# First version of a raw-semaphore DLRM tower: embedding gather, three CIN layers with DRAM-staged row replication, and a three-layer MLP over eight batch groups

A Trainium2 kernel in raw Bass, reviewed for correctness before it was run.

## The reference

~~~python
import numpy as np
import jax
import jax.numpy as jnp
def _softmax(x, axis=-1):
    return jax.nn.softmax(x, axis=axis)
def _gelu(x):
    return jax.nn.gelu(x, approximate=True)
def _silu(x):
    return jax.nn.silu(x)
def _sigmoid(x):
    return jax.nn.sigmoid(x)
def _layernorm(x, axis=-1, eps=1e-05):
    m = jnp.mean(x, axis=axis, keepdims=True)
    v = jnp.var(x, axis=axis, keepdims=True)
    return (x - m) / jnp.sqrt(v + eps)
def _scatter_add(tgt, idx, src, axis=0):
    return tgt.at[idx].add(src)
def _segment_sum(src, seg, n):
    return jax.ops.segment_sum(src, seg, n)
kernel_name = 'mk_dlrm_tower_d1_rec_r8_184d38'
def setup_inputs(seed: int=0):
    np.random.seed(seed)
    _w = jnp.asarray
    def _rec_inputs():
        import jax
        import jax.numpy as jnp
        _tk = jax.random.key(seed)
        dense_ctx = jax.random.normal(jax.random.fold_in(_tk, 190), (1024, 16), jnp.float32)
        ids = jnp.stack([jax.random.randint(jax.random.fold_in(_tk, 200 + f), (1024,), 0, v, jnp.int32) for f, v in enumerate([1000, 1000, 1250, 125000, 1000, 125000, 12500, 1250, 125000, 1000, 1250, 12500, 12500, 125000, 12500, 12500, 1250, 1250, 1000, 1250, 12500, 12500, 1250, 12500, 1250, 1000, 1000, 125000, 125000, 125000, 1000, 12500, 125000, 12500, 1250, 125000, 12500, 125000, 1250])], axis=1)
        tbl_0 = 0.05 * jax.random.normal(jax.random.fold_in(_tk, 500 + 0), (1000, 16), jnp.float32)
        tbl_1 = 0.05 * jax.random.normal(jax.random.fold_in(_tk, 500 + 1), (1000, 16), jnp.float32)
        tbl_2 = 0.05 * jax.random.normal(jax.random.fold_in(_tk, 500 + 2), (1250, 16), jnp.float32)
        tbl_3 = 0.05 * jax.random.normal(jax.random.fold_in(_tk, 500 + 3), (125000, 16), jnp.float32)
        tbl_4 = 0.05 * jax.random.normal(jax.random.fold_in(_tk, 500 + 4), (1000, 16), jnp.float32)
        tbl_5 = 0.05 * jax.random.normal(jax.random.fold_in(_tk, 500 + 5), (125000, 16), jnp.float32)
        tbl_6 = 0.05 * jax.random.normal(jax.random.fold_in(_tk, 500 + 6), (12500, 16), jnp.float32)
        tbl_7 = 0.05 * jax.random.normal(jax.random.fold_in(_tk, 500 + 7), (1250, 16), jnp.float32)
        tbl_8 = 0.05 * jax.random.normal(jax.random.fold_in(_tk, 500 + 8), (125000, 16), jnp.float32)
        tbl_9 = 0.05 * jax.random.normal(jax.random.fold_in(_tk, 500 + 9), (1000, 16), jnp.float32)
        tbl_10 = 0.05 * jax.random.normal(jax.random.fold_in(_tk, 500 + 10), (1250, 16), jnp.float32)
        tbl_11 = 0.05 * jax.random.normal(jax.random.fold_in(_tk, 500 + 11), (12500, 16), jnp.float32)
        tbl_12 = 0.05 * jax.random.normal(jax.random.fold_in(_tk, 500 + 12), (12500, 16), jnp.float32)
        tbl_13 = 0.05 * jax.random.normal(jax.random.fold_in(_tk, 500 + 13), (125000, 16), jnp.float32)
        tbl_14 = 0.05 * jax.random.normal(jax.random.fold_in(_tk, 500 + 14), (12500, 16), jnp.float32)
        tbl_15 = 0.05 * jax.random.normal(jax.random.fold_in(_tk, 500 + 15), (12500, 16), jnp.float32)
        tbl_16 = 0.05 * jax.random.normal(jax.random.fold_in(_tk, 500 + 16), (1250, 16), jnp.float32)
        tbl_17 = 0.05 * jax.random.normal(jax.random.fold_in(_tk, 500 + 17), (1250, 16), jnp.float32)
        tbl_18 = 0.05 * jax.random.normal(jax.random.fold_in(_tk, 500 + 18), (1000, 16), jnp.float32)
        tbl_19 = 0.05 * jax.random.normal(jax.random.fold_in(_tk, 500 + 19), (1250, 16), jnp.float32)
        tbl_20 = 0.05 * jax.random.normal(jax.random.fold_in(_tk, 500 + 20), (12500, 16), jnp.float32)
        tbl_21 = 0.05 * jax.random.normal(jax.random.fold_in(_tk, 500 + 21), (12500, 16), jnp.float32)
        tbl_22 = 0.05 * jax.random.normal(jax.random.fold_in(_tk, 500 + 22), (1250, 16), jnp.float32)
        tbl_23 = 0.05 * jax.random.normal(jax.random.fold_in(_tk, 500 + 23), (12500, 16), jnp.float32)
        tbl_24 = 0.05 * jax.random.normal(jax.random.fold_in(_tk, 500 + 24), (1250, 16), jnp.float32)
        tbl_25 = 0.05 * jax.random.normal(jax.random.fold_in(_tk, 500 + 25), (1000, 16), jnp.float32)
        tbl_26 = 0.05 * jax.random.normal(jax.random.fold_in(_tk, 500 + 26), (1000, 16), jnp.float32)
        tbl_27 = 0.05 * jax.random.normal(jax.random.fold_in(_tk, 500 + 27), (125000, 16), jnp.float32)
        tbl_28 = 0.05 * jax.random.normal(jax.random.fold_in(_tk, 500 + 28), (125000, 16), jnp.float32)
        tbl_29 = 0.05 * jax.random.normal(jax.random.fold_in(_tk, 500 + 29), (125000, 16), jnp.float32)
        tbl_30 = 0.05 * jax.random.normal(jax.random.fold_in(_tk, 500 + 30), (1000, 16), jnp.float32)
        tbl_31 = 0.05 * jax.random.normal(jax.random.fold_in(_tk, 500 + 31), (12500, 16), jnp.float32)
        tbl_32 = 0.05 * jax.random.normal(jax.random.fold_in(_tk, 500 + 32), (125000, 16), jnp.float32)
        tbl_33 = 0.05 * jax.random.normal(jax.random.fold_in(_tk, 500 + 33), (12500, 16), jnp.float32)
        tbl_34 = 0.05 * jax.random.normal(jax.random.fold_in(_tk, 500 + 34), (1250, 16), jnp.float32)
        tbl_35 = 0.05 * jax.random.normal(jax.random.fold_in(_tk, 500 + 35), (125000, 16), jnp.float32)
        tbl_36 = 0.05 * jax.random.normal(jax.random.fold_in(_tk, 500 + 36), (12500, 16), jnp.float32)
        tbl_37 = 0.05 * jax.random.normal(jax.random.fold_in(_tk, 500 + 37), (125000, 16), jnp.float32)
        tbl_38 = 0.05 * jax.random.normal(jax.random.fold_in(_tk, 500 + 38), (1250, 16), jnp.float32)
        _rk = jax.random.fold_in(_tk, 7)
        W_top1 = 0.0606339 * jax.random.normal(jax.random.fold_in(_tk, 801), (272, 512), jnp.float32)
        W_top2 = 0.0441942 * jax.random.normal(jax.random.fold_in(_tk, 802), (512, 256), jnp.float32)
        W_top3 = 0.0625 * jax.random.normal(jax.random.fold_in(_tk, 803), (256, 1), jnp.float32)
        b_top1 = jnp.zeros((512,), jnp.float32)
        b_top2 = jnp.zeros((256,), jnp.float32)
        return (dense_ctx, ids, tbl_0, tbl_1, tbl_2, tbl_3, tbl_4, tbl_5, tbl_6, tbl_7, tbl_8, tbl_9, tbl_10, tbl_11, tbl_12, tbl_13, tbl_14, tbl_15, tbl_16, tbl_17, tbl_18, tbl_19, tbl_20, tbl_21, tbl_22, tbl_23, tbl_24, tbl_25, tbl_26, tbl_27, tbl_28, tbl_29, tbl_30, tbl_31, tbl_32, tbl_33, tbl_34, tbl_35, tbl_36, tbl_37, tbl_38, W_top1, b_top1, W_top2, b_top2, W_top3)
    dense_ctx, ids, tbl_0, tbl_1, tbl_2, tbl_3, tbl_4, tbl_5, tbl_6, tbl_7, tbl_8, tbl_9, tbl_10, tbl_11, tbl_12, tbl_13, tbl_14, tbl_15, tbl_16, tbl_17, tbl_18, tbl_19, tbl_20, tbl_21, tbl_22, tbl_23, tbl_24, tbl_25, tbl_26, tbl_27, tbl_28, tbl_29, tbl_30, tbl_31, tbl_32, tbl_33, tbl_34, tbl_35, tbl_36, tbl_37, tbl_38, W_top1, b_top1, W_top2, b_top2, W_top3 = _rec_inputs()
    def _L0_rec_setup():
        import jax, jax.numpy as jnp
        import numpy as np
        LAYER_SIZES = [128, 128, 128]
        F0 = 39
        D = 16
        B = 256
        key = jax.random.key(seed)
        ks = jax.random.split(key, 4)
        field_nums = [F0, LAYER_SIZES[0] // 2, LAYER_SIZES[1] // 2]
        x = jax.random.normal(ks[0], (B, F0, D), dtype=jnp.float32)
        W0 = jax.random.normal(ks[1], (F0 * field_nums[0], LAYER_SIZES[0]), dtype=jnp.float32) * 0.05
        W1 = jax.random.normal(ks[2], (F0 * field_nums[1], LAYER_SIZES[1]), dtype=jnp.float32) * 0.05
        W2 = jax.random.normal(ks[3], (F0 * field_nums[2], LAYER_SIZES[2]), dtype=jnp.float32) * 0.05
        b0 = jnp.zeros((LAYER_SIZES[0],), jnp.float32)
        b1 = jnp.zeros((LAYER_SIZES[1],), jnp.float32)
        b2 = jnp.zeros((LAYER_SIZES[2],), jnp.float32)
        return {'x': x, 'W0': W0, 'W1': W1, 'W2': W2, 'b0': b0, 'b1': b1, 'b2': b2}
    _L0_rec_all = _L0_rec_setup()
    _L0_rec_in = {k: v for k, v in _L0_rec_all.items() if k in ('W0', 'W1', 'W2', 'b0', 'b1', 'b2')}
    del _L0_rec_all
    return {'dense_ctx': dense_ctx, 'ids': ids, 'tbl_0': tbl_0, 'tbl_1': tbl_1, 'tbl_2': tbl_2, 'tbl_3': tbl_3, 'tbl_4': tbl_4, 'tbl_5': tbl_5, 'tbl_6': tbl_6, 'tbl_7': tbl_7, 'tbl_8': tbl_8, 'tbl_9': tbl_9, 'tbl_10': tbl_10, 'tbl_11': tbl_11, 'tbl_12': tbl_12, 'tbl_13': tbl_13, 'tbl_14': tbl_14, 'tbl_15': tbl_15, 'tbl_16': tbl_16, 'tbl_17': tbl_17, 'tbl_18': tbl_18, 'tbl_19': tbl_19, 'tbl_20': tbl_20, 'tbl_21': tbl_21, 'tbl_22': tbl_22, 'tbl_23': tbl_23, 'tbl_24': tbl_24, 'tbl_25': tbl_25, 'tbl_26': tbl_26, 'tbl_27': tbl_27, 'tbl_28': tbl_28, 'tbl_29': tbl_29, 'tbl_30': tbl_30, 'tbl_31': tbl_31, 'tbl_32': tbl_32, 'tbl_33': tbl_33, 'tbl_34': tbl_34, 'tbl_35': tbl_35, 'tbl_36': tbl_36, 'tbl_37': tbl_37, 'tbl_38': tbl_38, 'W_top1': W_top1, 'b_top1': b_top1, 'W_top2': W_top2, 'b_top2': b_top2, 'W_top3': W_top3, 'L0_rec_W0': _L0_rec_in['W0'], 'L0_rec_W1': _L0_rec_in['W1'], 'L0_rec_W2': _L0_rec_in['W2'], 'L0_rec_b0': _L0_rec_in['b0'], 'L0_rec_b1': _L0_rec_in['b1'], 'L0_rec_b2': _L0_rec_in['b2']}
def reference(dense_ctx, ids, tbl_0, tbl_1, tbl_2, tbl_3, tbl_4, tbl_5, tbl_6, tbl_7, tbl_8, tbl_9, tbl_10, tbl_11, tbl_12, tbl_13, tbl_14, tbl_15, tbl_16, tbl_17, tbl_18, tbl_19, tbl_20, tbl_21, tbl_22, tbl_23, tbl_24, tbl_25, tbl_26, tbl_27, tbl_28, tbl_29, tbl_30, tbl_31, tbl_32, tbl_33, tbl_34, tbl_35, tbl_36, tbl_37, tbl_38, W_top1, b_top1, W_top2, b_top2, W_top3, L0_rec_W0, L0_rec_W1, L0_rec_W2, L0_rec_b0, L0_rec_b1, L0_rec_b2):
    import jax
    import jax.numpy as jnp
    def _L0_rec_ref(x, W0, W1, W2, b0, b1, b2):
        import jax, jax.numpy as jnp
        import numpy as np
        LAYER_SIZES = [128, 128, 128]
        F0 = 39
        D = 16
        B = 256
        Ws = [W0, W1, W2]
        bs = [b0, b1, b2]
        h = x
        outs = []
        n_layers = len(LAYER_SIZES)
        for i, S in enumerate(LAYER_SIZES):
            Fk = h.shape[1]
            Wr = Ws[i].reshape(F0, Fk, S)
            out = jax.nn.relu(jnp.einsum('bfd,bgd,fgs->bsd', x, h, Wr) + bs[i][None, :, None])
            if i != n_layers - 1:
                h, direct = (out[:, :S // 2], out[:, S // 2:])
            else:
                direct = out
            outs.append(direct)
        result = jnp.concatenate(outs, axis=1)
        return jnp.sum(result, axis=-1)
    e = jnp.stack([tbl_0[ids[:, 0]], tbl_1[ids[:, 1]], tbl_2[ids[:, 2]], tbl_3[ids[:, 3]], tbl_4[ids[:, 4]], tbl_5[ids[:, 5]], tbl_6[ids[:, 6]], tbl_7[ids[:, 7]], tbl_8[ids[:, 8]], tbl_9[ids[:, 9]], tbl_10[ids[:, 10]], tbl_11[ids[:, 11]], tbl_12[ids[:, 12]], tbl_13[ids[:, 13]], tbl_14[ids[:, 14]], tbl_15[ids[:, 15]], tbl_16[ids[:, 16]], tbl_17[ids[:, 17]], tbl_18[ids[:, 18]], tbl_19[ids[:, 19]], tbl_20[ids[:, 20]], tbl_21[ids[:, 21]], tbl_22[ids[:, 22]], tbl_23[ids[:, 23]], tbl_24[ids[:, 24]], tbl_25[ids[:, 25]], tbl_26[ids[:, 26]], tbl_27[ids[:, 27]], tbl_28[ids[:, 28]], tbl_29[ids[:, 29]], tbl_30[ids[:, 30]], tbl_31[ids[:, 31]], tbl_32[ids[:, 32]], tbl_33[ids[:, 33]], tbl_34[ids[:, 34]], tbl_35[ids[:, 35]], tbl_36[ids[:, 36]], tbl_37[ids[:, 37]], tbl_38[ids[:, 38]]], axis=1)
    z = _L0_rec_ref(e, L0_rec_W0, L0_rec_W1, L0_rec_W2, L0_rec_b0, L0_rec_b1, L0_rec_b2)
    z = z.reshape(z.shape[0], -1)
    h = jnp.concatenate([z, dense_ctx], axis=1)
    h = jnp.maximum(h @ W_top1 + b_top1, 0.0)
    h = jnp.maximum(h @ W_top2 + b_top2, 0.0)
    y = h @ W_top3
    return y
_drawn_inputs = setup_inputs
def setup_inputs(seed=0):
    import zlib
    import numpy as np
    out = dict(_drawn_inputs(seed))
    spreads = {'b_top1': (0.0, 0.8),
     'b_top2': (0.0, 0.8),
     'L0_rec_b0': (0.0, 0.316),
     'L0_rec_b1': (0.0, 0.461),
     'L0_rec_b2': (0.0, 0.274)}
    factors = {'tbl_0': 8.0,
     'tbl_1': 8.0,
     'tbl_2': 8.0,
     'tbl_3': 8.0,
     'tbl_4': 8.0,
     'tbl_5': 8.0,
     'tbl_6': 8.0,
     'tbl_7': 8.0,
     'tbl_8': 8.0,
     'tbl_9': 8.0,
     'tbl_10': 8.0,
     'tbl_11': 8.0,
     'tbl_12': 8.0,
     'tbl_13': 8.0,
     'tbl_14': 8.0,
     'tbl_15': 8.0,
     'tbl_16': 8.0,
     'tbl_17': 8.0,
     'tbl_18': 8.0,
     'tbl_19': 8.0,
     'tbl_20': 8.0,
     'tbl_21': 8.0,
     'tbl_22': 7.292,
     'tbl_23': 8.0,
     'tbl_24': 8.0,
     'tbl_25': 8.0,
     'tbl_26': 7.364,
     'tbl_27': 8.0,
     'tbl_28': 8.0,
     'tbl_29': 8.0,
     'tbl_30': 8.0,
     'tbl_31': 7.537,
     'tbl_32': 8.0,
     'tbl_33': 8.0,
     'tbl_34': 8.0,
     'tbl_35': 8.0,
     'tbl_36': 8.0,
     'tbl_37': 8.0,
     'tbl_38': 8.0,
     'L0_rec_W0': 6.481,
     'L0_rec_W1': 3.302,
     'dense_ctx': 5.762}
    for name, (base, spread) in spreads.items():
        noise = np.random.default_rng([zlib.crc32(name.encode()), seed]).standard_normal(out[name].shape)
        drawn = base * np.exp(spread * noise) if base else spread * noise
        out[name] = jnp.asarray(drawn.astype(out[name].dtype))
    for name, factor in factors.items():
        out[name] = (out[name] * factor).astype(out[name].dtype)
    return out
~~~

## The kernel

A first version; none has passed the check yet.

The kernel computes the whole tower in fp32 for eight groups of 128 samples. It gathers 39 embeddings per sample, transposes them to field-major rows and stages them in DRAM, so that strided and broadcast DMAs can lay out the operands of every field-pair product. VectorE forms the pair products into a four-slot ring, TensorE contracts them against pre-arranged weights, and ScalarE applies bias and relu. The symmetric first layer is folded to seven weight tiles. Each engine runs its own loop with hand-written semaphores, and the next group's gather, transpose and first layer overlap the present group's later layers and MLP.

~~~python
from contextlib import ExitStack
import numpy as np
import concourse.bass as bass
from concourse import mybir
F32 = mybir.dt.float32
I32 = mybir.dt.int32
U32 = mybir.dt.uint32
ALU = mybir.AluOpType
ACT = mybir.ActivationFunctionType
AX = mybir.AxisListType
P = 128
FIELDS = 39
FP = 40
D = 16
BATCH = 1024
GROUPS = BATCH // P
K = 4
DK = D // K
N = DK * P
S = 128
H = 64
QI, QN = 5, 8
RJ, RN = 4, 16
PAIR_TILES = QI * RJ
ROT, ROWS0 = 3, 3 * FP
FAR = 23
TILES0 = (4, 3)
DOUBLE = 2 * FP
RING = 4
SLOTS0 = 2 * K
SLOTS12 = QI * K
SLOTS = SLOTS0 + 2 * SLOTS12
ACCS = 3 * K
M1, M2 = 512, 256
T1, T2 = M1 // P, M2 // P
DENSE = 16
def build(nc, io, tables):
    ctx = ExitStack()
    with ctx:
        def sb(name, shape, dt=F32):
            return ctx.enter_context(nc.sbuf_tensor(name, shape, dt))
        def ps(name, shape):
            return ctx.enter_context(nc.psum_tensor(name, shape, F32))
        def sem(name):
            return ctx.enter_context(nc.semaphore(name))
        x_rows = nc.dram_tensor("x_rows", (GROUPS, K, DOUBLE, N), F32).ap()
        h_rows = [nc.dram_tensor(f"h{n}_rows", (GROUPS, K, H, N), F32).ap() for n in (1, 2)]
        w0 = sb("w0", [ROWS0, sum(TILES0), S])
        w12 = [sb(f"w{n}", [P, PAIR_TILES, S]) for n in (1, 2)]
        wt1 = sb("wt1", [P, 2, M1])
        wt1d = sb("wt1d", [DENSE, M1])
        wt2 = sb("wt2", [P, T1, M2])
        wt3 = sb("wt3", [P, T2])
        bias = sb("bias", [P, 3])
        bt1 = sb("bt1", [P, T1])
        bt2 = sb("bt2", [P, T2])
        dense = sb("dense", [DENSE, BATCH])
        ident = sb("ident", [P, P])
        ids = sb("ids", [P, FIELDS], I32)
        xg = sb("xg", [P, FP, D])
        xt = sb("xt", [FP, K, N])
        lx = sb("lx", [ROWS0, 2, 2, N])
        ly = sb("ly", [ROWS0, 2, 4, N])
        xa = sb("xa", [P, K, QI, N])
        hb = sb("hb", [P, K, RJ, N])
        z = sb("z", [P, RING, 4, N])
        hst = sb("hst", [P, K, N])
        r01 = sb("r01", [P, K, N])
        r2 = sb("r2", [P, K, N])
        zs01 = sb("zs01", [P, P])
        zs2 = sb("zs2", [P, P])
        h1 = sb("h1", [P, T1, P])
        h2 = sb("h2", [P, T2, P])
        y = sb("y", [1, P])
        acc = [ps(f"acc{k}", [P, N]) for k in range(K)]
        xt_ps = [ps(f"xt_ps{i}", [P, N]) for i in range(2)]
        h1_ps = ps("h1_ps", [P, T1, P])
        h2_ps = ps("h2_ps", [P, 4, P])
        w0_loaded = sem("w0_loaded")
        w_loaded = [sem(f"w{n}_loaded") for n in (1, 2)]
        small_loaded = sem("small_loaded")
        w0_folded = sem("w0_folded")
        ident_zeroed = sem("ident_zeroed")
        pad_zeroed = sem("pad_zeroed")
        ident_made = sem("ident_made")
        ids_loaded = sem("ids_loaded")
        gathered = sem("gathered")
        x_transposed = sem("x_transposed")
        xt_copied = sem("xt_copied")
        x_stored = sem("x_stored")
        l0_loaded = [sem(f"l0_loaded{i}") for i in range(2)]
        xa_loaded = [sem(f"xa_loaded{k}") for k in range(K)]
        hb_loaded = [sem(f"hb_loaded{k}") for k in range(K)]
        z_ready = sem("z_ready")
        z_used = sem("z_used")
        acc_copied = sem("acc_copied")
        h_copied = sem("h_copied")
        h_stored = [[sem(f"h{n}_stored{k}") for k in range(K)] for n in (1, 2)]
        r01_summed = sem("r01_summed")
        r2_summed = sem("r2_summed")
        mlp1_done = sem("mlp1_done")
        h1_ready = sem("h1_ready")
        mlp2_done = sem("mlp2_done")
        h2_ready = sem("h2_ready")
        mlp3_done = sem("mlp3_done")
        y_ready = sem("y_ready")
        y_stored = sem("y_stored")
        block = ctx.enter_context(nc.Block())
        def slot0(g, k, u):
            return SLOTS * g + 2 * k + u
        def slot12(g, layer, k, i):
            return SLOTS * g + SLOTS0 + SLOTS12 * (layer - 1) + QI * k + i
        def acc_no(g, layer, k):
            return ACCS * g + K * layer + k
        def window(view, steps):
            return bass.AP(view.tensor, view.offset, steps)
        SMALL = [(wt1, "wt1"), (wt1d, "wt1d"), (wt2, "wt2"), (wt3, "wt3"), (bias, "bias"), (bt1, "bt1"),
                 (bt2, "bt2"), (dense, "dense")]
        @block.sync
        def _(sp):
            sp.dma_start(w0[:], io["w0a"]).then_inc(w0_loaded, 16)
            sp.dma_start(z[0:ROWS0, 0, 0:2, :].rearrange("p a n -> p (a n)")[:, 0:7 * S],
                         io["w0b"].rearrange("p t s -> p (t s)")).then_inc(w0_loaded, 16)
            for dst, name in SMALL:
                sp.dma_start(dst[:], io[name]).then_inc(small_loaded, 16)
            for n in range(2):
                sp.dma_start(w12[n][:], io[f"w{n + 1}"]).then_inc(w_loaded[n], 16)
            def load_l0(g, k):
                rows = x_rows[g, k]
                for c in range(ROT):
                    sp.dma_start(lx[FP * c:FP * (c + 1), k % 2],
                                 window(rows, [[N, FP], [FAR * N, 2], [1, N]])).then_inc(l0_loaded[k % 2], 16)
                    sp.dma_start(ly[FP * c:FP * (c + 1), k % 2],
                                 window(x_rows[g, k, c:c + 1], [[N, FP], [ROT * N, 4], [1, N]])
                                 ).then_inc(l0_loaded[k % 2], 16)
            def load_xa(g, k):
                sp.dma_start(xa[:, k], window(x_rows[g, k], [[0, RN], [QI * N, QN], [1, QI * N]])
                             ).then_inc(xa_loaded[k], 16)
            def load_hb(g, layer, k):
                sp.wait_ge(h_stored[layer - 1][k], 16 * (g + 1))
                sp.dma_start(hb[:, k], window(h_rows[layer - 1][g, k], [[RJ * N, RN], [0, QN], [1, RJ * N]])
                             ).then_inc(hb_loaded[k], 16)
            sp.wait_ge(x_stored, 32)
            load_l0(0, 0)
            load_l0(0, 1)
            load_xa(0, 0)
            sp.wait_ge(z_ready, slot0(0, 0, 1) + 1)
            load_l0(0, 2)
            load_hb(0, 1, 0)
            sp.wait_ge(z_ready, slot0(0, 1, 1) + 1)
            load_l0(0, 3)
            for k in range(1, K):
                load_xa(0, k)
                load_hb(0, 1, k)
            with sp.Fori(0, GROUPS - 1) as g:
                for k in range(K):
                    sp.wait_ge(z_ready, slot12(g, 1, k, QI - 1) + 1)
                    load_hb(g, 2, k)
                sp.wait_ge(x_stored, 32 * (g + 2))
                load_l0(g + 1, 0)
                load_l0(g + 1, 1)
                for k in range(K):
                    sp.wait_ge(z_ready, slot12(g, 2, k, QI - 1) + 1)
                    load_xa(g + 1, k)
                for k in range(K):
                    if k < 2:
                        sp.wait_ge(z_ready, slot0(g + 1, k, 1) + 1)
                        load_l0(g + 1, k + 2)
                    load_hb(g + 1, 1, k)
            for k in range(K):
                sp.wait_ge(z_ready, slot12(GROUPS - 1, 1, k, QI - 1) + 1)
                load_hb(GROUPS - 1, 2, k)
        @block.gpsimd
        def _(pool):
            def gather(g):
                pool.dma_start(ids[:], io["ids"][g]).then_inc(ids_loaded, 16)
                pool.wait_ge(ids_loaded, 16 * (g + 1))
                for f in range(FIELDS):
                    nc.gpsimd.indirect_dma_start(
                        xg[:, f, :], None, tables[f],
                        bass.IndirectOffsetOnAxis(ids[:, f:f + 1].bitcast(U32), 0)).then_inc(gathered, 16)
            nc.gpsimd.memset(ident[:], 0.0).then_inc(ident_zeroed, 1)
            nc.gpsimd.memset(xg[:, FIELDS, :], 0.0).then_inc(pad_zeroed, 1)
            gather(0)
            pool.wait_ge(ident_zeroed, 1)
            nc.gpsimd.affine_select(out=ident[:], in_=ident[:], compare_op=ALU.not_equal, fill=1.0, base=0,
                                    pattern=[[-1, P]], channel_multiplier=1).then_inc(ident_made, 1)
            with pool.Fori(1, GROUPS) as g:
                pool.wait_ge(gathered, 16 * FIELDS * g)
                pool.wait_ge(x_transposed, K * g)
                gather(g)
        @block.vector
        def _(dve):
            dve.wait_ge(w0_loaded, 32)
            nc.vector.tensor_tensor(w0[:].rearrange("p t s -> p (t s)"), w0[:].rearrange("p t s -> p (t s)"),
                                    z[0:ROWS0, 0, 0:2, :].rearrange("p a n -> p (a n)")[:, 0:7 * S],
                                    ALU.add).then_inc(w0_folded, 1)
            dve.wait_ge(w0_folded, 1)
            def free_slot(n, static=None):
                if static is None or static >= RING:
                    dve.wait_ge(z_used, n - RING + 1)
            def products0(g, k, first=False):
                dve.wait_ge(l0_loaded[k % 2], 16 * 2 * ROT * (2 * g + k // 2 + 1))
                for u, tiles in enumerate(TILES0):
                    n = slot0(g, k, u)
                    free_slot(n, slot0(0, k, u) if first else None)
                    nc.vector.tensor_tensor(
                        z[0:ROWS0, (2 * k + u) % RING, 0:tiles, :],
                        lx[:, k % 2, u:u + 1, :].to_broadcast([ROWS0, tiles, N]),
                        ly[:, k % 2, 4 - tiles:4, :], ALU.mult).then_inc(z_ready, 1)
            def products12(g, layer, k):
                dve.wait_ge(xa_loaded[k], 16 * (g + 1))
                dve.wait_ge(hb_loaded[k], 16 * (2 * g + layer))
                for i in range(QI):
                    free_slot(slot12(g, layer, k, i))
                    nc.vector.tensor_tensor(
                        z[:, slot12(0, layer, k, i) % RING],
                        xa[:, k, i:i + 1, :].to_broadcast([P, RJ, N]), hb[:, k], ALU.mult).then_inc(z_ready, 1)
            def sum_positions(out, r, done):
                nc.vector.tensor_reduce(out[:], r[:].rearrange("p k (d b) -> p b (k d)", b=P), AX.X,
                                        ALU.add).then_inc(done, 1)
            def sum01(g):
                dve.wait_ge(acc_copied, acc_no(g, 1, K - 1) + 1)
                dve.wait_ge(mlp1_done, g)
                sum_positions(zs01, r01, r01_summed)
            def sum2(g):
                dve.wait_ge(acc_copied, acc_no(g, 2, K - 1) + 1)
                sum_positions(zs2, r2, r2_summed)
            def group(g):
                for k in range(K):
                    products12(g, 1, k)
                for k in range(K):
                    products12(g, 2, k)
                    if k == 1:
                        sum01(g)
            for k in range(K):
                products0(0, k, first=True)
            with dve.Fori(0, GROUPS - 1) as g:
                group(g)
                for k in range(K):
                    products0(g + 1, k)
                    if k == 1:
                        sum2(g)
            group(GROUPS - 1)
            sum2(GROUPS - 1)
        @block.tensor
        def _(pe):
            def transposes(g, first=False):
                pe.wait_ge(gathered, 16 * FIELDS * (g + 1))
                for k in range(K):
                    if not (first and k < 2):
                        pe.wait_ge(xt_copied, K * g + k - 1)
                    for d in range(DK):
                        last = nc.tensor.transpose(xt_ps[k % 2][0:FP, d * P:(d + 1) * P],
                                                   xg[:, :, k * DK + d], ident[:])
                    last.then_inc(x_transposed, 1)
            def open_acc(g, layer, k, first=False):
                if not first:
                    pe.wait_ge(acc_copied, acc_no(g, layer, k) - K + 1)
            def layer0(g, k, first=False):
                open_acc(g, 0, k, first)
                t = 0
                for u, tiles in enumerate(TILES0):
                    pe.wait_ge(z_ready, slot0(g, k, u) + 1)
                    for v in range(tiles):
                        last = nc.tensor.matmul(acc[k][:], w0[:, t, :], z[0:ROWS0, (2 * k + u) % RING, v, :],
                                                start=(t == 0), stop=(t == sum(TILES0) - 1))
                        t += 1
                    last.then_inc(z_used, 1)
            def layer12(g, layer, k):
                open_acc(g, layer, k)
                for i in range(QI):
                    pe.wait_ge(z_ready, slot12(g, layer, k, i) + 1)
                    for j in range(RJ):
                        t = RJ * i + j
                        last = nc.tensor.matmul(acc[k][:], w12[layer - 1][:, t, :],
                                                z[:, slot12(0, layer, k, i) % RING, j, :],
                                                start=(t == 0), stop=(t == PAIR_TILES - 1))
                    last.then_inc(z_used, 1)
            def mlp1(g):
                pe.wait_ge(r01_summed, g + 1)
                pe.wait_ge(r2_summed, g + 1)
                for t in range(T1):
                    m = slice(t * P, (t + 1) * P)
                    nc.tensor.matmul(h1_ps[:, t, :], wt1[:, 0, m], zs01[:], start=True, stop=False)
                    nc.tensor.matmul(h1_ps[:, t, :], wt1[:, 1, m], zs2[:], start=False, stop=False)
                    last = nc.tensor.matmul(h1_ps[:, t, :], wt1d[:, m], dense[:, bass.ds(g * P, P)],
                                            start=False, stop=True)
                last.then_inc(mlp1_done, 1)
            def mlp2(g):
                pe.wait_ge(h1_ready, g + 1)
                for t in range(T2):
                    for s in range(T1):
                        last = nc.tensor.matmul(h2_ps[:, t, :], wt2[:, s, t * P:(t + 1) * P], h1[:, s, :],
                                                start=(s == 0), stop=(s == T1 - 1))
                last.then_inc(mlp2_done, 1)
            def mlp3(g):
                pe.wait_ge(h2_ready, g + 1)
                for s in range(T2):
                    last = nc.tensor.matmul(h2_ps[0:1, 2, :], wt3[:, s:s + 1], h2[:, s, :],
                                            start=(s == 0), stop=(s == T2 - 1))
                last.then_inc(mlp3_done, 1)
            pe.wait_ge(ident_made, 1)
            pe.wait_ge(pad_zeroed, 1)
            transposes(0, first=True)
            pe.wait_ge(w0_folded, 1)
            for k in range(K):
                layer0(0, k, first=True)
            for n in range(2):
                pe.wait_ge(w_loaded[n], 16)
            pe.wait_ge(small_loaded, 16 * len(SMALL))
            with pe.Fori(0, GROUPS - 1) as g:
                for k in range(K):
                    layer12(g, 1, k)
                transposes(g + 1)
                for k in range(K):
                    layer12(g, 2, k)
                for k in range(K):
                    layer0(g + 1, k)
                    if k == 2:
                        mlp1(g)
                mlp2(g)
                mlp3(g)
            for layer in (1, 2):
                for k in range(K):
                    layer12(GROUPS - 1, layer, k)
            mlp1(GROUPS - 1)
            mlp2(GROUPS - 1)
            mlp3(GROUPS - 1)
        @block.scalar
        def _(act):
            def copy_xt(g):
                act.wait_ge(x_stored, 32 * g)
                for k in range(K):
                    act.wait_ge(x_transposed, K * g + k + 1)
                    nc.scalar.copy(xt[:, k, :], xt_ps[k % 2][0:FP, :]).then_inc(xt_copied, 1)
                act.wait_ge(xt_copied, K * (g + 1))
                for copy in range(2):
                    act.dma_start(x_rows[g, :, FP * copy:FP * (copy + 1)].rearrange("k f n -> f k n"),
                                  xt[:]).then_inc(x_stored, 16)
            def relu(out, in_, col):
                rows = slice(out.start_partition(), out.start_partition() + out.shape[0])
                return nc.scalar.activation(out, in_, ACT.Relu, bias=bias[rows, col:col + 1])
            def hidden(g, layer, k, rows):
                act.wait_ge(h_stored[layer][k], 16 * g)
                relu(hst[rows, k, :], acc[k][rows, :], layer).then_inc(h_copied, 1)
            def store_hidden(g, layer, k, rows):
                act.wait_ge(h_copied, 2 * K * g + K * layer + k + 1)
                act.dma_start(h_rows[layer][g, k], hst[rows, k, :]).then_inc(h_stored[layer][k], 16)
            low, high = slice(0, H), slice(H, S)
            def layer0(g, k, first=False):
                act.wait_ge(z_used, slot0(g, k, 1) + 1)
                hidden(g, 0, k, low)
                store_hidden(g, 0, k, low)
                if not first:
                    act.wait_ge(r01_summed, g)
                relu(r01[high, k, :], acc[k][high, :], 0).then_inc(acc_copied, 1)
            def layer1(g, k):
                act.wait_ge(z_used, slot12(g, 1, k, QI - 1) + 1)
                hidden(g, 1, k, high)
                store_hidden(g, 1, k, high)
                relu(r01[low, k, :], acc[k][low, :], 1).then_inc(acc_copied, 1)
            def layer2(g, k):
                act.wait_ge(z_used, slot12(g, 2, k, QI - 1) + 1)
                act.wait_ge(r2_summed, g)
                relu(r2[:, k, :], acc[k][:], 2).then_inc(acc_copied, 1)
            def mlp1(g):
                act.wait_ge(mlp1_done, g + 1)
                for t in range(T1):
                    last = nc.scalar.activation(h1[:, t, :], h1_ps[:, t, :], ACT.Relu, bias=bt1[:, t:t + 1])
                last.then_inc(h1_ready, 1)
            def mlp2(g):
                act.wait_ge(mlp2_done, g + 1)
                for t in range(T2):
                    last = nc.scalar.activation(h2[:, t, :], h2_ps[:, t, :], ACT.Relu, bias=bt2[:, t:t + 1])
                last.then_inc(h2_ready, 1)
            def mlp3(g):
                act.wait_ge(mlp3_done, g + 1)
                act.wait_ge(y_stored, 16 * g)
                nc.scalar.copy(y[:], h2_ps[0:1, 2, :]).then_inc(y_ready, 1)
                act.wait_ge(y_ready, g + 1)
                act.dma_start(io["out"][g:g + 1, :] if isinstance(g, int) else io["out"][bass.ds(g, 1), :],
                              y[:]).then_inc(y_stored, 16)
            act.wait_ge(small_loaded, 16 * len(SMALL))
            copy_xt(0)
            for k in range(K):
                layer0(0, k, first=True)
            with act.Fori(0, GROUPS - 1) as g:
                for k in range(K):
                    layer1(g, k)
                copy_xt(g + 1)
                for k in range(K):
                    layer2(g, k)
                for k in range(K):
                    layer0(g + 1, k)
                    if k == 2:
                        mlp1(g)
                mlp2(g)
                mlp3(g)
            for k in range(K):
                layer1(GROUPS - 1, k)
            for k in range(K):
                layer2(GROUPS - 1, k)
            mlp1(GROUPS - 1)
            mlp2(GROUPS - 1)
            mlp3(GROUPS - 1)
            act.wait_ge(y_stored, 16 * GROUPS)
def tile_rows0(W):
    Wp = np.zeros((FP, FP, S), W.dtype)
    Wp[:FIELDS, :FIELDS] = W.reshape(FIELDS, FIELDS, S)
    ab, ba = np.zeros((2, ROWS0, sum(TILES0), S), W.dtype)
    t = 0
    for u, tiles in enumerate(TILES0):
        for v in range(4 - tiles, 4):
            for c in range(ROT):
                for f in range(FP):
                    a, b = (f + FAR * u) % FP, (f + ROT * v + c) % FP
                    ab[FP * c + f, t] = Wp[a, b]
                    if (a - b) % FP not in (0, FP // 2):
                        ba[FP * c + f, t] = Wp[b, a]
            t += 1
    return ab, ba
def tile_rows12(W, maps):
    Wp = np.zeros((QN * QI, H, S), W.dtype)
    Wp[:FIELDS] = W.reshape(FIELDS, H, S)[:, :, maps]
    return Wp.reshape(QN, QI, RN, RJ, S).transpose(2, 0, 1, 3, 4).reshape(P, PAIR_TILES, S)
def kernel(**inputs):
    import concourse.bacc as bacc
    from concourse.bass_utils import run_bass_kernel_spmd
    a = {name: np.asarray(v) for name, v in inputs.items()}
    direct_first = np.r_[H:S, 0:H]
    w0a, w0b = tile_rows0(a["L0_rec_W0"])
    top1 = a["W_top1"]
    arrays = {
        "ids": a["ids"].reshape(GROUPS, P, FIELDS),
        "w0a": w0a, "w0b": w0b,
        "w1": tile_rows12(a["L0_rec_W1"], direct_first),
        "w2": tile_rows12(a["L0_rec_W2"], np.arange(S)),
        "wt1": np.stack([np.concatenate([top1[H:S], top1[0:H]]), top1[S:2 * S]], axis=1),
        "wt1d": top1[2 * S:],
        "wt2": a["W_top2"].reshape(T1, P, M2).transpose(1, 0, 2),
        "wt3": a["W_top3"].reshape(T2, P).T,
        "bias": np.stack([a["L0_rec_b0"], a["L0_rec_b1"][direct_first], a["L0_rec_b2"]], axis=1),
        "bt1": a["b_top1"].reshape(T1, P).T,
        "bt2": a["b_top2"].reshape(T2, P).T,
        "dense": a["dense_ctx"].T,
    }
    arrays |= {f"tbl_{f}": a[f"tbl_{f}"] for f in range(FIELDS)}
    arrays = {name: np.ascontiguousarray(v) for name, v in arrays.items()}
    nc = bacc.Bacc("TRN2", target_bir_lowering=False, num_devices=1)
    io = {name: nc.dram_tensor("in_" + name, v.shape, mybir.dt.from_np(v.dtype), kind="ExternalInput").ap()
          for name, v in arrays.items()}
    io["out"] = nc.dram_tensor("out_y", (GROUPS, P), F32, kind="ExternalOutput").ap()
    build(nc, io, [io[f"tbl_{f}"] for f in range(FIELDS)])
    r = run_bass_kernel_spmd(nc, [{"in_" + name: v for name, v in arrays.items()}], core_ids=[0])
    return r.results[0]["out_y"].reshape(BATCH, 1)
~~~

## The check

The check is the build for the chip, then a run in the instruction-level simulator with its race detector on. The run must end, and the outputs must be finite and agree with the reference within bounds. The ways it can end:

A. it passes
B. a data race: two accesses to the same memory (SBUF, PSUM or DRAM) that nothing orders, a PSUM bank conflict among them
C. a semaphore race: a wait that different increments can meet, or an increment or clear that is not ordered with a wait and can change what the wait sees
D. deadlock or hang: instructions wait on each other for ever, whether the build finds the cycle, the simulator stops, or the run times out
E. NaN or inf turns up in an output or on the way
F. wrong values: finite, but they differ from the reference by more than the check allows
G. a read of memory that was never written or still holds another tile's data, or an access out of bounds
H. the build refuses the kernel: no space, an operand or instruction that the hardware rules do not allow, or a check of the builder such as low-precision accumulation
I. the chip stops the program with an error

## The review, before the run

**z ring.** Slot numbers run 0..47 per group. Since 48 % 4 = 0, the static index `slot12(0, layer, k, i) % RING` matches the running number. VectorE waits `z_used >= n - RING + 1`, and TensorE consumes in the same order: layer 0, layer 1, layer 2, then layer 0 of g+1. The first four slots skip the wait. Slot 0 first holds `w0b`, and `dve.wait_ge(w0_folded, 1)` protects it. Safe.

**Accumulators.** `acc_no = 12g + 4*layer + k`, and ScalarE increments `acc_copied` in exactly that order. `open_acc` waits for the preceding user of `acc[k]`. The increment sits on the second relu, and ScalarE has already waited on `h_copied` for the first. Safe.

**PSUM.** Four `acc`, two `xt_ps`, `h1_ps` and `h2_ps` take eight banks.
- `xt_ps`: trip g, k=0 waits `4g-1`, which covers copy k=2 of the previous group. k=1 waits `4g`. Safe.
- `h1_ps` and `h2_ps` hold several groups per bank, but they are opened and closed one after another. The Trainium skill's PSUM page says a starting matmul clears bits and leaves data, so finished columns survive.
- `mlp2(g+1)` cannot write `h2_ps` while ScalarE copies y. It needs `h1_ready >= g+2`, which ScalarE gives only after `mlp3(g)`.

**lx, ly.** Each load adds 6*16 = 96. VectorE waits `96*(2g + k//2 + 1)` on the parity semaphore. Reloads follow `z_ready` of the last reader, so no two loads of one parity are in flight together.

**xa, hb.** `xa[k]` reloads after layer 2's last product. `hb[k]` reloads after layer 1's and then layer 2's last product. The counts `16*(g+1)` and `16*(2g+layer)` match.

**hst, r01, r2, zs01, zs2.** `hst` waits `h_stored >= 16g`. `r01` high waits `r01_summed`, and its low half follows in ScalarE order. `zs01` waits `mlp1_done >= g`, and `zs2` follows it in VectorE order. Safe.

**DRAM staging.** `x_rows` and `h_rows` have separate space per group. Readers wait for the full `x_stored` (32 per group) or `h_stored` count, and the writer drains each count before its next store.

**Gather.** Both `ids` and `xg` are guarded by `gathered >= 624g` and `x_transposed >= 4g`. Field 39 is zeroed once and TensorE waits on it.

**Progress.** `sum2(g)` comes after `products0(g+1, 1)`, and TensorE asks for it only after `layer0(g+1, 2)`. SP loads `(g+1, 2)` before blocking on `h_stored` for k=0, and `(g+1, 3)` before blocking for k=1. The epilogue loads only `hb` for group 7, because trip 6 loaded the rest. No cycle was found.

**Layer 0 fold.** u=0 gives differences 0..11. u=1 with v=1..3 gives -20..-12. With mirrors this covers all 40 residues. Differences 0 and 20 are not doubled, and `ba` excludes exactly those. The highest row read is 62 of 80.

**Layouts.** In `tile_rows12` the partition is r*8+q and t = 4i+j, matching `load_xa`, `load_hb` and the matmul loop. The layer 1 map swap agrees with `bias` column 1 and the `wt1` halves. `(k d)` merges because the k stride of 512 equals 4*128.

**Uninitialised reads.** Layer 0 reads only partitions 0..119 and the tiles written. Nothing else is read beyond what was written.

**Numerics.** Everything is fp32, including PSUM sums.

**Space.** The tiles sum to about 210,120 bytes per partition. The Trainium skill's SBUF page leaves about 208 KiB (212,992 bytes) after the descriptor scratch, so it fits with under 3 KB spare. About 44 semaphores are used.

**Least trust.** The builder's acceptance of some forms deserves it: `load_xa` and `load_hb` pair a `[16, 8, n]` source with a `[128, RJ or QI, N]` destination of equal size; `window` rebuilds an access pattern from an offset holding a loop register; `out.start_partition()` is called as a method; and SBUF is nearly full. The ordering and arithmetic are closed by the lines above.

A 68%, B 6%, C 3%, D 4%, E 1%, F 4%, G 2%, H 11%, I 1%.

Forecast: A

## The result

The version passed the check.

## Why

The run shows only that the check passed. No earlier version and no run with a wait left out is shown, so what follows comes from reading the code.

**The z ring.** Slot n sits where slot n-4 sat. `dve.wait_ge(z_used, n - RING + 1)` makes VectorE wait until uses 0 to n-4 are finished, because TensorE takes the slots in order. With 8 + 20 + 20 = 48 slots per group and 48 % 4 = 0, the static index agrees with the running number in every trip. With `n - RING`, TensorE could still be reading slot n-4 while VectorE overwrote it.

**The accumulators.** `open_acc` waits for `acc_no(g, layer, k) - K + 1`, which includes the copy of the previous user of `acc[k]`. One less would leave ScalarE's second relu possibly still reading the bank when the next layer's first matmul wrote it. The hidden half alone lets the next layer's operands through, so the data path does not order that second relu.

**The transposes.** Bank `xt_ps[0]` is used for k = 0 and k = 2 of one group. `pe.wait_ge(xt_copied, K * g + k - 1)` asks for 4g + 1 at k = 2, so copy k = 0 is done. With 4g the two could meet in the bank.

**Shared DMA semaphores.** Six loads feed one `l0_loaded` parity, and VectorE waits for the whole 96 of each batch. SP issues the next batch of that parity only after the products that read the last one have raised `z_ready`. The 39 gathers and the two `x_rows` stores are also waited on by full totals before the next batch starts.

**Progress in SP's queue.** In the loop's last `for k`, `load_l0(g + 1, k + 2)` stands before `load_hb(g + 1, 1, k)`. Suppose all four `load_hb` calls came first. SP would stop at k = 2 on `h_stored[0][2]`. That store follows layer 0's products for k = 2, whose rows SP would load only afterwards. That order would hang.

**The MLP buffers.** `sum01` waits on `mlp1_done`, and `sum2` follows it on VectorE. The wait looks redundant: `acc_copied` for layer 1 of group g already follows `mlp1(g-1)` in TensorE's order. A removal of it is not run.

**The fold.** Tiles with u = 0 give differences 0 to 11, and u = 1 gives -20 to -12. With the mirrored weights every ordered pair of the 40 fields appears once. Without `not in (0, FP // 2)`, differences 0 and 20 would count twice and give finite wrong sums.

**The pad field.** `memset(xg[:, FIELDS, :], 0.0)` matters although the pad's weights are zero. Unwritten memory is NaN in the simulator, and NaN on the way fails the check, whatever the weights are.

**Halves and layouts.** `direct_first` moves layer 1's direct maps to the low partitions. The bias column, the relu slices and the two halves of `wt1` all follow it. Swapping `wt1` alone would give wrong values.

**Space.** The tiles take 210,120 bytes per partition and the builder placed them. One more tile the size of `hst` (8,192 bytes) would exceed the 212,992 bytes that the review quotes.

The evidence does not settle which waits are needed rather than implied by others, nor how close the output came to its bounds.

## On a chip

The pass leaves open whether the hand-written ordering, the replicating DMAs from DRAM and the fp32 results behave the same under real engine and DMA timing, and it says nothing about speed on silicon. No chip run is shown, so this rests on nothing shown.

## The review in hindsight

The forecast was right. What decided it was counting each wait against its increments: 48 slots per group, 12 accumulator copies, 96 per row load, and then following SP's order through "SP loads `(g+1, 2)` before blocking on `h_stored` for k=0". That closed the ordering and hang cases with lines of code.

The place named as least trusted was the builder's acceptance of a few forms, such as the `[16, 8, n]` sources, the rebuilt access patterns and the nearly full SBUF. All were accepted. The space concern had already been narrowed by the review's own sum of 210,120 bytes, which leaves out any rounding by the builder.

The review rightly gives "`zs01` waits `mlp1_done >= g`" as the ordering; by reading, the layer 1 `acc_copied` wait also orders the same accesses through TensorE's program order. The verdict does not depend on it.

## What to carry to other kernels

In a kernel with hand-written semaphores and software pipelining, write the running number of each ring slot and accumulator, and check that the wait before each reuse includes the last user of that place and that the static index agrees with the number in every trip. Where several DMAs share a semaphore, wait only for the full total and issue the next batch only after it has been consumed; the Trainium skill's page "DMA: Bandwidth & Descriptors" says that partial counts do not show which bytes have landed. In each issuing queue, check that no blocking wait stands before a load which the awaited result itself needs.
